# A change to a kernel

A Trainium2 kernel in raw Bass. Each change is traced through the code before it is run; then its result is given, and at the end why.

## The inputs

From the reference program:

~~~python
kernel_name = 'mk_flamingo_gated_d4_seqx_r8_2d7bed'
~~~

The reference program's inputs, by name, type and shape:

~~~text
x: float32 [128, 64, 128]
ctx_1024: float32 [128, 64, 128]
mask_BxS2_bf0: bool [128, 64]
g_xattn: float32 [4]
g_ffn: float32 [4]
L0_xattn_Wq: float32 [128, 8]
L0_xattn_bq: float32 [8]
L0_xattn_Wout: float32 [128, 128]
L0_xattn_bout: float32 [128]
L0_ffn_rhs: float32 [128, 128]
L1_xattn_Wq: float32 [128, 128]
L1_xattn_bq: float32 [128]
L1_xattn_Wk: float32 [128, 128]
L1_xattn_bk: float32 [128]
L1_xattn_Wv: float32 [128, 128]
L1_xattn_bv: float32 [128]
L1_xattn_Wo: float32 [128, 128]
L1_xattn_bo: float32 [128]
L1_ffn_weight: float32 [128, 128]
L2_ffn_w_gate: float32 [512, 128]
L2_ffn_w_up: float32 [512, 128]
L2_ffn_w_down: float32 [128, 512]
L3_xattn_Wq: float32 [128, 128]
L3_xattn_bq: float32 [128]
L3_xattn_Wk: float32 [128, 128]
L3_xattn_bk: float32 [128]
L3_xattn_Wv: float32 [128, 128]
L3_xattn_bv: float32 [128]
L3_xattn_Wo: float32 [128, 128]
L3_xattn_bo: float32 [128]
L3_ffn_q_w: float32 [1024, 128]
L3_ffn_k_w: float32 [1024, 128]
L3_ffn_v_w: float32 [64, 128, 128]
L3_ffn_o_w: float32 [64, 128, 128]
L3_ffn_sel_v_w: float32 [64, 128]
L3_ffn_sel_o_w: float32 [64, 128]
L3_ffn_route_scale: float32 [1]
~~~

## The kernel

This version passes the check below. Parts that the changes do not touch are left out, as marked.

~~~python
from contextlib import ExitStack, contextmanager
import numpy as np
import concourse.bass as bass
from concourse import mybir
ALU = mybir.AluOpType
ACT = mybir.ActivationFunctionType
F32 = mybir.dt.float32
F32R = mybir.dt.float32r
BF16 = mybir.dt.bfloat16
U8 = mybir.dt.uint8
AX = mybir.AxisListType
P = 128
B, S, D = 128, 64, 128
TILES = B * S // P
# ... lines 15 to 17 left out
SH, SE = 8, 8
# ... lines 19 to 23 left out
def straight(stages, bufs=2, tiles=TILES):
    for t in range(tiles + max(lag for lag, _ in stages)):
        for lag, step in stages:
            if 0 <= t - lag < tiles:
                step(t - lag, (t - lag) % bufs, (t - lag) // bufs)
def first(i, n):
    return isinstance(i, int) and i < n
def wait_alone(eng, *waits):
    if not all(isinstance(value, int) for _, value in waits):
        for _, value in waits:
            eng.lower_val(value)
        eng.wait_ge(waits[0][0], 1)
    for sem, value in waits:
# ... lines 37 to 39 left out
    ident = np.eye(P, dtype=np.float32)
# ... lines 41 to 63 left out
class Core:
# ... lines 65 to 69 left out
    def scope(self):
        outer, self.stack = self.stack, ExitStack()
        outer_sems, self.scope_sems = self.scope_sems, []
        try:
            with self.stack:
                yield
                if self.scope_sems:
                    self.nc.clear_and_free_semaphores(self.scope_sems)
                    self.nc.all_engine_barrier()
        finally:
            self.stack, self.scope_sems = outer, outer_sems
    def sb(self, name, shape, dt=F32):
        return self.stack.enter_context(self.nc.sbuf_tensor(name, list(shape), dt))
    def psum(self, name, shape, dt=F32):
        bank = 1024 if dt == BF16 else 512
        size = int(np.prod(shape[1:]))
        t = self.stack.enter_context(self.nc.psum_tensor("ps_" + name, [P, -(-size // bank) * bank], dt))
        view = t[0:shape[0], 0:size]
        if len(shape) == 3:
            view = view.rearrange("p (a b) -> p a b", a=shape[1])
        if len(shape) == 4:
            view = view.rearrange("p (a b c) -> p a b c", a=shape[1], b=shape[2])
        return view
    def sem(self, name):
        self.scope_sems.append(self.nc.alloc_semaphore(name=name))
        return self.scope_sems[-1]
    def sems(self, prefix, *names):
        return {n: self.sem(f"{prefix}_{n}") for n in names}
def col(ap1d):
    return ap1d.rearrange("(p a) -> p a", a=1)
def on_all(ap1d, n):
    return ap1d.rearrange("(a n) -> a n", a=1).broadcast_to([P, n])
# ... lines 102 to 107 left out
        C[name] = k.sb("c_" + name, shape)
    C["gates"] = k.sb("gates", [P, 8])
    C["ones"] = k.sb("ones", [P, P])
    C["ident16"] = k.sb("ident16", [P, P], BF16)
    C["minus_half"] = k.sb("minus_half", [P, 1])
    raw = k.sb("gates_raw", [P, 8])
# ... lines 114 to 116 left out
        def _(sp):
            for name in ("ident", "half_heads", "quarter_heads", "half_mask"):
                sp.dma_start(C[name][:], A["c_" + name]).then_inc(q["loaded"], 16)
            sp.dma_start(raw[:, 0:4], on_all(A["g_xattn"], 4)).then_inc(q["loaded"], 16)
            sp.dma_start(raw[:, 4:8], on_all(A["g_ffn"], 4)).then_inc(q["loaded"], 16)
        @block.scalar
        def _(act):
            act.wait_ge(q["loaded"], 96)
            act.activation(C["gates"][:], raw[:], ACT.Tanh).then_inc(q["tanh"], 1)
        @block.vector
        def _(dve):
            dve.memset(C["ones"][:], 1.0).then_inc(q["set"], 1)
            dve.memset(C["minus_half"][:], -0.5).then_inc(q["set"], 1)
            dve.wait_ge(q["loaded"], 96)
            dve.tensor_copy(C["ident16"][:], C["ident"][:]).then_inc(q["set"], 1)
def turn(k, prefix, pairs, ident, dt, scales=None):
    nc = k.nc
    with k.scope():
        ps = [k.psum(f"{prefix}_ps{n}", [P, P], dt) for n in range(2)]
# ... lines 136 to 138 left out
            def _(pe):
                for n, (_, src) in enumerate(pairs):
                    if n >= 2:
                        pe.wait_ge(q["kept"], n - 1)
                    pe.transpose(ps[n % 2][:], src, ident).then_inc(q["turned"], 1)
            @block.vector
            def _(dve):
                for n, (dst, _) in enumerate(pairs):
                    dve.wait_ge(q["turned"], n + 1)
                    dve.tensor_copy(dst, ps[n % 2][:]).then_inc(q["kept"], 1)
# ... lines 149 to 187 left out
        small = {n: k.sb("l0_" + n, [P, 4, N]) for n in ("var", "rstd", "nmr")}
# ... lines 189 to 205 left out
            def at(g, s, r):
                if g % U == U - 1:
                    step(g // U, g // U % 2)
# ... lines 209 to 224 left out
            def _(pool):
                def rstd(g, s, r):
                    pool.wait_ge(q["var_eps"], g + 1)
                    if g >= 4:
                        pool.wait_ge(q["xhat"], N * (g - 3))
                    pool.tensor_tensor(small["rstd"][:, s], small["var"][:, s], C["minus_half"][:].broadcast_to([P, N]),
                                       ALU.pow).then_inc(q["rstd"], 1)
                straight([(0, rstd)], 4, groups)
# ... lines 233 to 343 left out
        small = k.sb("lag_small", [P, 4])
# ... lines 345 to 351 left out
        ps_w = [k.psum(f"lag_w{n}", [P, D]) for n in range(2)]
        ps_o = [k.psum(f"lag_o{n}", [P, TILES, 4]) for n in range(2)]
# ... lines 354 to 392 left out
            def _(act):
                act.preload_act_table(ACT.Exp)
                act.wait_ge(q["d"], MAX_KNOWN)
                act.activation(w2[:, 1], corr[:], ACT.Exp, bias=small[:, 0:1]).then_inc(q["exp"], 1)
# ... lines 397 to 427 left out
                    link(dve.tensor_scalar(OUT0[:, half], ps_o[half], bout[:], C["gates"][:, 0:1],
                                           ALU.add, ALU.mult))
def prepare_weights(k, A, W):
# ... lines 431 to 444 left out
    C = W["C"]
    NB = 1 + 4 + 4 + 4
    with k.scope():
        raw = k.sb("pq_raw", [P, NB, P])
# ... lines 449 to 464 left out
        ps_w = k.psum("pa_turn", [P, 4, D])
# ... lines 466 to 518 left out
                link(dve.tensor_scalar(diag[:], C["ident"][:], amax[:, 1:2], C["gates"][:, 4:5], ALU.mult, ALU.mult))
# ... lines 520 to 537 left out
                    dve.tensor_scalar(bv_wide[:, n], C["ones"][:], bv[:, n:n + 1], None, ALU.mult).then_inc(q["wide"], 1)
                dve.wait_ge(q["turned"], 1)
                for n, m in enumerate("qkvo"):
                    dve.tensor_copy(W[f"at1_{m}"][:], ps_w[:, n]).then_inc(q["kept"], 1)
# ... lines 542 to 547 left out
                    dve.tensor_scalar(W[f"at{layer}_bias"][:], bo[:, n], gate, None, ALU.mult).then_inc(q["scaled"], 1)
                    dve.tensor_scalar(W[f"at{layer}_o"][:], W[f"at{layer}_o"][:], gate, None, ALU.mult).then_inc(q["scaled"], 1)
# ... lines 550 to 586 left out
        for lag, step in steps:
            if 0 <= slot - lag < count:
                step(slot - lag, (slot - lag) % GROUP_BUFS)
def feed_forward_int(k, A, C, W, X, layer, OUT0):
# ... lines 591 to 593 left out
    N, NB = GROUP, GROUP_BUFS
# ... lines 595 to 600 left out
        small = {n: k.sb(f"{name}_{n}", [P, NB, N]) for n in ("var", "rstd", "nmr", "amax", "scale", "inv", "out_scale")}
# ... lines 602 to 742 left out
def softmax_attention(k, A, C, W, X, CT, layer, out=None):
    nc = k.nc
    W = {n: W[f"at{layer}_{n}"] for n in ("q", "k", "v", "o", "bias", "bq", "bk")}
# ... lines 746 to 750 left out
    last = lambda v: min(v, TILES)
    with k.scope():
        stats = k.sb(name + "_stats", [P, 2 * N, 6])
        mv = k.sb(name + "_mv", [P, 4, N, 2])
        small = {n: k.sb(f"{name}_{n}", [P, 4, N]) for n in ("var", "rstd", "nmr")}
# ... lines 756 to 767 left out
        if masked:
            causal = k.sb(name + "_causal", [P, S])
            padding = k.sb(name + "_padding", [P, TILES, S], U8)
            mask = k.sb(name + "_mask", [P, TILES, S])
# ... lines 772 to 783 stand in the diff
        def by_group(step):
            def at(i, s, r):
                if i % N == N - 1:
                    step(i // N, i // N % 4)
            return at
# ... lines 789 to 792 left out
        with nc.Block() as block:
            @block.sync
            def _(sp):
# ... lines 796 to 801 left out
                def store(i, s, r):
# ... lines 803 to 809 left out
            def _(pool):
# ... lines 811 to 819 left out
                def centre(i, s, r):
# ... lines 821 to 832 left out
                stages = [(10, centre)] if masked else []
                straight(stages + [(7, add_bias), (1, by_group(rstd)), (8, widen)], NS)
            @block.vector
            def _(dve):
                for s in range(NS):
                    dve.tensor_copy(val_wide[:, s, :, :, HD], C["half_mask"][:].unsqueeze(1).broadcast_to([P, HEADS, 2]))\
                        .then_inc(q["ones"], 1)
                def build_mask(i, s, r):
                    if i % CHUNK == 0:
                        if i == 0:
                            dve.wait_ge(q["consts"], 48)
                        dve.scalar_tensor_tensor(out=mask[:, i:i + CHUNK], in0=padding[:, i:i + CHUNK], scalar=NEG,
                                                 in1=causal[:].unsqueeze(1).broadcast_to([P, CHUNK, S]),
                                                 op0=ALU.mult, op1=ALU.min).then_inc(q["mask"], 1)
                def final(i, s, r):
                    dve.wait_ge(q["out"], i + 1)
                    dve.wait_ge(q["biased"], i + 1)
                    dve.tensor_tensor(tile_of(X, i), out_ps, tile_of(X, i), ALU.add).then_inc(q["x"], 1)
                def normalise(i, s, r):
                    dve.wait_ge(q["pv"], i + 1)
# ... lines 853 to 856 left out
                    dve.tensor_tensor(heads_out[:, s].rearrange("p (h d) -> p h d", h=HEADS), pv[:, :, 0:HD],
                                      rsum[:, s].unsqueeze(2).broadcast_to([P, HEADS, HD]), ALU.mult)\
                        .then_inc(q["heads"], 1)
                def read_scores(i, s, r):
# ... lines 861 to 871 left out
                def centre(i, s, r):
# ... lines 873 to 881 left out
                def place_values(i, s, r):
# ... lines 883 to 890 left out
                def negated_mean(g, s):
# ... lines 892 to 896 left out
                def moments(i, s, r):
                    dve.bn_stats(stats[:, i % (2 * N)], X[:, i]).then_inc(q["stats"], 1)
                def aggregate(i, s, r):
                    dve.wait_ge(q["stats"], i + 1)
                    dve.bn_aggr(mv[:, i // N % 4, i % N], stats[:, i % (2 * N)]).then_inc(q["moments"], 1)
# ... lines 902 to 909 stand in the diff
                act.preload_act_table(ACT.Exp)
                def norm(i, s, r):
# ... lines 912 to 915 left out
                    act.activation(xhat[:, s], X[:, i], ACT.Identity, bias=small["nmr"][:, g, i % N:i % N + 1],
                                   scale=small["rstd"][:, g, i % N:i % N + 1]).then_inc(q["xhat"], 1)
                def keep_heads(i, s, r):
                    act.wait_ge(q["h_turned"], i + 1)
                    if i >= NS:
                        act.wait_ge(q["out"], i - NS + 1)
                    act.activation(heads_T[:, s], ps_a[:, 1], ACT.Copy).then_inc(q["h_kept"], 1)
                def keep_probs(part):
                    def step(i, s, r):
                        act.wait_ge(q["p_turned"], 2 * i + part + 1)
                        if i >= NS:
                            act.wait_ge(q["pv"], i - NS + 1)
                        act.activation(probs_T[:, s, part * HALF // 2:(part + 1) * HALF // 2], ps_t, ACT.Copy)\
                            .then_inc(q["p_kept"], 1)
# ... lines 930 to 941 left out
                def keep_x(i, s, r):
# ... lines 943 to 945 left out
                    act.activation(xT[:, s], ps_a[:, 0], ACT.Copy).then_inc(q["xT"], 1)
                straight([(13, keep_heads), (8, keep_q), (11, keep_probs(0)), (6, norm), (11, keep_probs(1)), (7, keep_x),
                          (10, exp)], NS)
            @block.tensor
            def _(pe):
# ... lines 951 to 958 stand in the diff
                    pe.wait_ge(q["heads"], i + 1)
# ... lines 960 to 973 stand in the diff
                                          probs_T[:, s, j, b * S:(b + 1) * S],
# ... lines 975 to 978 left out
                    def step(i, s, r):
                        pe.wait_ge(q["exp"], i + 1)
                        if 2 * i + part:
                            pe.wait_ge(q["p_kept"], 2 * i + part)
                        for n in range(HALF // 2):
                            j = part * HALF // 2 + n
                            m = pe.transpose(ps_t[:, n], probs[:, s, 2 * j:2 * j + 2].rearrange("p h k -> p (h k)"),
                                             C["ident"][:])
                        m.then_inc(q["p_turned"], 1)
# ... lines 988 to 1013 left out
                def turn_x(i, s, r):
                    pe.wait_ge(q["xhat"], i + 1)
                    if i:
# ... lines 1017 to 1022 stand in the diff
def retention(k, A, C, X):
# ... lines 1024 to 1027 left out
    with k.scope():
# ... lines 1029 to 1032 left out
        small = {n: k.sb("re_" + n, [P, 4, N]) for n in ("var", "rstd", "nmr")}
# ... lines 1034 to 1047 left out
        ps_o = [k.psum(f"re_o{n}", [P, D]) for n in range(2)]
# ... lines 1049 to 1053 left out
        def by_group(step):
            def at(i, s, r):
                if i % N == N - 1:
                    step(i // N, i // N % 4, i // N % 2)
            return at
# ... lines 1059 to 1154 left out
                    dve.scalar_tensor_tensor(out=X[:, i], in0=ps_o[s % 2], scalar=C["gates"][:, 2:3], in1=X[:, i],
                                             op0=ALU.mult, op1=ALU.add).then_inc(q["x"], 1)
# ... lines 1157 to 1181 left out
                    def step(g, s, b):
                        act.wait_ge(q["q_turned"], g + 1)
                        if g >= 2:
                            act.wait_ge(q["scores"], N * (g - 1))
                        for j in range(lo, lo + HALF // 2):
                            act.activation(q_wide[:, b, :, j], ps_q, ACT.Copy, scale=C["half_heads"][:, j:j + 1])\
                                .then_inc(q["wide"], 1)
# ... lines 1189 to 1251 left out
def feed_forward_gated(k, A, C, W, X):
# ... lines 1253 to 1255 left out
    with k.scope():
# ... lines 1257 to 1277 left out
        def by_group(step):
            def at(i, s, r):
                if i % N == N - 1:
                    step(i // N, i // N % NG, i // N % 2)
            return at
        with nc.Block() as block:
# ... lines 1284 to 1371 left out
            def _(act):
# ... lines 1373 to 1396 left out
                def normalise(g, s, b):
# ... lines 1398 to 1413 left out
            def _(pe):
# ... lines 1415 to 1435 left out
                def turn_x(g, s, b):
# ... lines 1437 to 1439 left out
                    for n in range(N):
                        m = pe.transpose(ps_x[:, n], x_shifted[:, b, n], C["ident"][:])
# ... lines 1442 to 1511 stand in the diff
    if kind == "v":
        if not first(t, 2):
            return "o", t - 2, h + SH - back
        return None if t == 0 else ("v", 0, h + SH - back)
    if isinstance(t, int) and t == TILES - 1:
        return "o", t - 1, h + SH - back
# ... lines 1518 to 1525 stand in the diff
        xT = k.sb("sw_xT", [P, 2, P])
        xT_high = k.sb("sw_xT_high", [P, 2, P], F32R)
        xT_low = k.sb("sw_xT_low", [P, 2, P], F32R)
# ... lines 1529 to 1536 left out
        ctx_low = k.sb("sw_ctx_low", [P, 2, SH, 2, S], F32R)
        scaled = k.sb("sw_scaled", [P, 4, HALF_E, P])
        v_part = k.sb("sw_v_part", [P, SH, 2, P])
        v_pair = k.sb("sw_v_pair", [P, 2, 2, P])
        v = k.sb("sw_v", [P, SH, P])
        o_part = k.sb("sw_o_part", [P, 2, 2, P])
        o_rest = k.sb("sw_o_rest", [P, HALF_E, P])
        o_pair = k.sb("sw_o_pair", [P, 2, 2, P])
# ... lines 1545 to 1556 left out
        ps_a = [k.psum(f"sw_a{n}", [P, HALF_E, P]) for n in range(2)]
        ps_w = [k.psum(f"sw_w{n}", [P, 512]) for n in range(2)]
        ps_s = k.psum("sw_s", [P, SH, S])
        ps_m = k.psum("sw_m", [P, 2, P])
        q = k.sems("sw", *LN_SEMS, "place", "zeros", "x_turned", "xT", "xT_high", "xT_low", "logits", "decays",
                   "ranked", "u", "uT", "scores", "top", "shift", "exp", "p_turned", "p_kept", "rsum",
                   "ctx", "ctx_high", "ctx_low", "v", "v_paired", "o_first", "o_added", "o_paired", "o_half", "y")
        a_made = {n: k.sem("sw_a_made_" + n) for n in "vo"}
        d_made = {n: k.sem("sw_d_made_" + n) for n in "vo"}
        d_mixed = {n: k.sem("sw_d_mixed_" + n) for n in "vo"}
        a_scaled = {n: k.sem("sw_a_scaled_" + n) for n in "vo"}
        pooled = {n: k.sem("sw_pooled_" + n) for n in "vo"}
# ... lines 1569 to 1577 stand in the diff
                def fetch(i, s, rd):
                    if not first(i, 2):
                        sp.wait_ge(q["xhat"], i - 1)
                    tile_in(x[:, s], i).then_inc(x_loaded[s], 16)
                def fetch_residual(i, s, rd):
                    if not first(i, 2):
                        sp.wait_ge(d_mixed["o"], 32 * (i - 2) + 1)
                    tile_in(x_res[:, s], i).then_inc(res_loaded[s], 16)
# ... lines 1586 to 1592 stand in the diff
            def _(pool):
                def rstd(i, s, rd):
# ... lines 1595 to 1602 left out
                    def step(i, s, rd):
                        u = SH * i + h
                        pool.wait_ge(a_scaled["v"], 4 * u + 4)
                        pool.wait_ge(d_mixed["v"], 4 * u + 4)
                        pool.tensor_tensor(v_pair[:, h % 2], v_part[:, h], scaled[:, h % 4, 2:4], ALU.add)\
                            .then_inc(pooled["v"], 1)
                        pool.wait_ge(pooled["v"], u + 1)
                        if h == 0 and not first(i, 1):
                            pool.wait_ge(q["ctx"], 2 * i)
                        pool.tensor_tensor(v[:, h], v_pair[:, h % 2, 0], v_pair[:, h % 2, 1], ALU.add).then_inc(q["v"], 1)
                    return step
                def add_o(h):
                    def step(i, s, rd):
                        if h == 0:
                            return
# ... lines 1618 to 1624 stand in the diff
                            pool.wait_ge(q["o_half"], u + 1)
                            pool.tensor_tensor(o_rest[:, 2:4], scaled[:, 0, 2:4], scaled[:, 1, 2:4], ALU.add)\
                                .then_inc(pooled["o"], 2)
                        else:
                            pool.wait_ge(pooled["o"], u)
                            pool.tensor_tensor(o_rest[:, 0:2], o_rest[:, 0:2], scaled[:, h % 4, 0:2], ALU.add)\
                                .then_inc(q["o_half"], 1)
                            pool.wait_ge(q["o_half"], u + 1)
# ... lines 1633 to 1635 left out
                def finish(i, s, rd):
                    pool.wait_ge(pooled["o"], SH * i + SH)
                    pool.wait_ge(d_mixed["o"], 32 * i + 32)
                    pool.tensor_tensor(o_pair[:, 0], o_rest[:, 0:2], o_rest[:, 2:4], ALU.add).then_inc(q["o_paired"], 1)
                    pool.wait_ge(q["o_paired"], 2 * i + 1)
                    pool.tensor_tensor(o_pair[:, 1], o_pair[:, 0], o_part[:, s], ALU.add).then_inc(q["o_paired"], 1)
                    pool.wait_ge(q["o_paired"], 2 * i + 2)
# ... lines 1643 to 1651 stand in the diff
                def scale(kind, h):
                    gates = gate_v if kind == "v" else gate_o
# ... lines 1654 to 1659 stand in the diff
                        if before is not None:
                            act.wait_ge(pooled[before[0]], SH * before[1] + before[2] + 1)
                        for e in range(HALF_E):
                            act.activation(scaled[:, h % 4, e], ps_a[h % 2][:, e], ACT.Copy,
                                           scale=gates[:, s, h, HALF_E + e:HALF_E + e + 1]).then_inc(a_scaled[kind], 1)
# ... lines 1665 to 1685 left out
                    def step(i, s, rd):
                        act.wait_ge(q["u"], 2 * i + n + 1)
                        if n == 0 and not first(i, 1):
                            act.wait_ge(q["scores"], i)
                        act.activation(uT[:, 4 * n:4 * n + 4], ps_w[n].rearrange("p (h t) -> p h t", h=4), ACT.Copy)\
                            .then_inc(q["uT"], 1)
                    return step
                def keep_ctx(b):
                    def step(i, s, rd):
                        act.wait_ge(q["ctx"], 2 * i + b + 1)
                        if b == 0 and not first(i, 2):
                            act.wait_ge(d_made["o"], SH * (i - 1))
                        act.activation(ctx_high[:, s, :, b], ps_w[b].rearrange("p (h t) -> p h t", h=SH), ACT.Copy)\
                            .then_inc(q["ctx_high"], 1)
                    return step
                def exp_scores(i, s, rd, lo):
                    act.wait_ge(q["shift"], i + 1)
                    if lo == 0 and not first(i, 2):
                        act.wait_ge(q["p_turned"], 2 * (i - 1))
# ... lines 1705 to 1721 stand in the diff
                    def step(i, s, rd):
                        ln_moment(dve, q, L, x[:, s], i, s, (x_loaded[s], 16 * rd + 16), n)
                    return step
                def norm(i, s, rd):
                    ln_xhat(dve, q, L, x[:, s], i, s, q["x_turned"])
                def sums(n):
                    def step(i, s, rd):
                        dve.wait_ge(q["exp"], SH * i + SH) if n == 0 else dve.wait_ge(q["rsum"], 3 * i + n)
                        if n == 0:
                            ins = dve.reciprocal(rsum[:, 0], total[:, s])
                        elif n == 1:
                            ins = dve.tensor_tensor(rsum[:, 1], rsum[:, 0], norm16[:, s, SH:], ALU.mult)
                        else:
                            ins = dve.tensor_tensor(gate_o[:, s], chosen[:, s, SH:],
                                                    rsum[:, 1].unsqueeze(2).broadcast_to([P, SH, SE]), ALU.mult)
                        ins.then_inc(q["rsum"], 1)
                    return step
                def mix(kind, h, half):
                    gates = gate_v if kind == "v" else gate_o
# ... lines 1741 to 1764 left out
                def route(n):
                    def step(i, s, rd):
                        ops = [
# ... lines 1768 to 1781 left out
                            lambda: dve.tensor_tensor(r["sel"][:], r["sel1"][:], r["sel2"][:], ALU.add),
                            lambda: dve.tensor_tensor(chosen[:, s], r["p"][:], r["sel"][:], ALU.mult),
                            lambda: dve.tensor_tensor(rm["sum"][:], rm["m1"][:], rm["m2"][:], ALU.add),
# ... lines 1785 to 1788 left out
                            lambda: dve.tensor_tensor(gate_v[:, s], chosen[:, s, 0:SH],
                                                      norm16[:, s, 0:SH].unsqueeze(2).broadcast_to([P, SH, SE]), ALU.mult),
                        ]
# ... lines 1792 to 1797 stand in the diff
                            dve.wait_ge(a_scaled["v"], 32 * (i - 1))
                        ops[n]().then_inc(q["ranked"], 1)
                    return step
                def low_ctx(b):
                    def step(i, s, rd):
                        dve.wait_ge(q["ctx_high"], 2 * i + b + 1)
                        dve.tensor_tensor(ctx_low[:, s, :, b], ps_w[b].rearrange("p (h t) -> p h t", h=SH),
                                          ctx_high[:, s, :, b].bitcast(F32), ALU.subtract).then_inc(q["ctx_low"], 1)
# ... lines 1806 to 1817 left out
                between = {
                    "v": [[], [], [(2, sums(0))], [(2, sums(1))], [(2, sums(2))], [], *R[0:5], R[5] + R[6], R[7],
                          R[8] + R[9], R[10], R[11]],
                    "o": [R[12], R[13] + R[14], R[15] + R[16], [(1, peak)], [(1, shifts)], R[17], R[18],
# ... lines 1822 to 1831 stand in the diff
                def unit(kind, h):
# ... lines 1833 to 1841 stand in the diff
                            lhs = {n: c[:, s, h].rearrange("p b t -> p (b t)") for n, c in (("high", ctx_high), ("low", ctx_low))}
                        w = W[kind]
                        for bank, experts, freed, made in ((ps_a[h % 2], slice(HALF_E, SE), a_scaled, a_made[kind]),
                                                           (ps_d[h % 2], slice(0, HALF_E), d_mixed, d_made[kind])):
                            waits = ready + ([] if before is None else [(freed[before[0]], n)])
                            ready = []
# ... lines 1848 to 1853 left out
                def turn_x(i, s, rd):
# ... lines 1855 to 1857 left out
                    pe.transpose(ps_m[:, 0], L["xhat"][:, s], C["ident"][:]).then_inc(q["x_turned"], 1)
                def turn_probs(i, s, rd, lo):
                    wait_alone(pe, (q["exp"], SH * i + SH))
                    for h in range(lo, lo + 4):
                        for b in range(2):
                            t = slice(b * S, (b + 1) * S)
# ... lines 1864 to 1876 stand in the diff
                                          start=True, stop=True)
                        m.then_inc(q["u"], 1)
# ... lines 1879 to 1890 left out
                def scores(i, s, rd):
                    waits = [(q["uT"], 2 * i + 2)]
                    if not first(i, 1):
                        waits.append((q["p_kept"], i))
                    wait_alone(pe, *waits)
                    for b in range(2):
# ... lines 1897 to 1902 stand in the diff
                stages += [vs[5], (1, pair_keys(1)), vs[6], vs[7], os[0], (1, scores), os[1], (2, context)]
                stages += os[2:]
                straight(stages)
def program(nc, A, out):
    k = Core(nc)
    C, W = {}, {}
# ... lines 1909 to 1930 left out
def kernel(**inputs):
# ... lines 1932 to 1934 left out
    arrays, A = {}, {}
# ... lines 1936 to 1940 left out
    for name, a in arrays.items():
        A[name] = nc.dram_tensor("in_" + name, a.shape, mybir.dt.from_np(a.dtype), kind="ExternalInput").ap()
# ... lines 1943 to 1948 left out
~~~

## The check

Each version is built for the chip and then run in the instruction-level simulator with its race detector on. The run must end, and the outputs must be finite and agree with the reference within bounds. A version can fail by a data race, a semaphore race, a deadlock, NaN or inf, wrong values, a read of memory that it has not written, or a refusal by the build. The simulator fills memory that was never written with NaN and refuses most reads of bytes that still belong to an earlier tile.

## Change 1, to the kernel above

~~~diff
--- before.py
+++ after.py
@@ -772,12 +772,12 @@
             raw = k.sb(name + "_raw", [P, NS, HEADS, S])
         ps_s = k.psum(name + "_scores", [P, 4, 512])[:, :, 0:QUARTER * S].rearrange("p r (j s) -> p r j s", j=QUARTER)
         ps_t = k.psum(name + "_turned", [P, HALF // 2, P])
-        ps_a = k.psum(name + "_a", [P, 2, P])
+        ps_a = k.psum(name + "_a", [P, 3, P])
         ps_qkv = k.psum(name + "_qkv", [P, 3, P])
         ps_v = ps_qkv[:, 2]
         ps_o = k.psum(name + "_o", [P, 512])
         pv = ps_o[:, 0:HEADS * (HD + 1)].rearrange("p (h d) -> p h d", h=HEADS)
-        out_ps = ps_o[:, 256:256 + D]
+        out_ps = ps_a[:, 2]
         q = k.sems(name, "stats", "moments", "var_eps", "rstd", "nmr", "xhat", "consts", "x_turned", "xT", "proj", "qT", "keyT",
                    "key", "val", "ones", "scores", "mask", "masked", "top", "centred", "exp", "p_turned", "p_kept", "pv",
                    "rsum", "heads", "h_turned", "h_kept", "out", "x", "biased", "stored")
@@ -902,8 +902,8 @@
                 def variance(g, s):
                     dve.wait_ge(q["moments"], N * g + N)
                     dve.tensor_scalar(small["var"][:, s], mv[:, s, :, 1], EPS, None, ALU.add).then_inc(q["var_eps"], 1)
-                stages = [(10, read_scores), (14, final), (10, centre), (2, by_group(negated_mean)), (0, moments),
-                          (1, aggregate), (1, by_group(variance)), (8, place_values), (12, normalise)]
+                stages = [(10, read_scores), (10, centre), (14, final), (2, by_group(negated_mean)), (0, moments),
+                          (1, aggregate), (1, by_group(variance)), (12, normalise), (8, place_values)]
                 straight(([(7, build_mask)] if masked else []) + stages, NS)
             @block.scalar
             def _(act):
@@ -951,8 +951,7 @@
                 pe.wait_ge(q["ones"], NS)
                 def output(i, s, r):
                     pe.wait_ge(q["h_kept"], i + 1)
-                    pe.wait_ge(q["heads"], last(i + 2))
-                    if i == TILES - 1:
+                    if i:
                         pe.wait_ge(q["x"], i)
                     pe.matmul(out_ps, heads_T[:, s], W["o"][:], start=True, stop=True).then_inc(q["out"], 1)
                 def turn_heads(i, s, r):
@@ -960,14 +959,13 @@
                     pe.wait_ge(q["xT"], last(i + 6))
                     if i + 6 > TILES:
                         pe.wait_ge(q["h_kept"], i)
+                        pe.wait_ge(q["x"], i - 1)
                     pe.transpose(ps_a[:, 1], heads_out[:, s], C["ident"][:]).then_inc(q["h_turned"], 1)
                 def weigh(i, s, r):
                     pe.wait_ge(q["p_kept"], 2 * i + 2)
                     pe.wait_ge(q["val"], i + 1)
-                    if i >= 2:
-                        pe.wait_ge(q["x"], i - 1)
-                    elif i == 1:
-                        pe.wait_ge(q["heads"], 1)
+                    if i:
+                        pe.wait_ge(q["heads"], i)
                     for j in range(HALF):
                         for b in range(2):
                             m = pe.matmul(ps_o[b * S:(b + 1) * S, 2 * j * (HD + 1):2 * (j + 1) * (HD + 1)],
@@ -1017,6 +1015,8 @@
                         pe.wait_ge(q["xT"], i)
                     if i >= 6:
                         pe.wait_ge(q["h_kept"], i - 5)
+                    if i >= 7:
+                        pe.wait_ge(q["x"], i - 6)
                     pe.transpose(ps_a[:, 0], xhat[:, s], C["ident"][:]).then_inc(q["x_turned"], 1)
                 straight([(13, turn_heads), (14, output), (8, project), (11, turn_probs(0)), (12, weigh), (11, turn_probs(1)),
                           (7, turn_x), (9, scores)], NS)
@@ -1442,70 +1442,8 @@
                     m.then_inc(q["x_turned"], 1)
                 straight([(11, gate_up), (15, turn_h), (16, down), (6, by_group(turn_x))], 8)
 HALF_E = SE // 2
-RANK = 20
-def prepare_switch(k, A, C):
-    nc = k.nc
-    W = {}
-    for n in ("v", "o"):
-        W[n] = {part: k.sb(f"sw_{n}_{part}", [P, SH, SE, P], F32R) for part in ("high", "low")}
-    W["pair"] = k.sb("sw_pair", [P, SH, P])
-    W["sel"] = k.sb("sw_sel", [P, P])
-    W["route"] = k.sb("sw_route", [P, 2, SH])
-    with k.scope():
-        raw = k.sb("swp_raw", [P, 2, SH, P])
-        sel = k.sb("swp_sel", [P, P])
-        staged = k.sb("swp_staged", [P, 3, 2, SE, P])
-        rs = k.sb("swp_rs", [P, 1])
-        ps = [k.psum(f"swp_pair{n}", [P, 4, P]) for n in range(2)]
-        ps_sel = k.psum("swp_sel", [P, P])
-        q = k.sems("swp", "small", "pair_ps", "sel_ps", "kept", "high", "low")
-        weights_in = [k.sem(f"swp_weights_in{n}") for n in range(SH)]
-        with nc.Block() as block:
-            @block.sync
-            def _(sp):
-                for n, m in enumerate(("q_w", "k_w")):
-                    sp.dma_start(raw[:, n], A[f"L3_ffn_{m}"].rearrange("(h p) d -> p h d", p=P)).then_inc(q["small"], 16)
-                for n, m in enumerate(("sel_v_w", "sel_o_w")):
-                    sp.dma_start(sel[n * S:(n + 1) * S], A[f"L3_ffn_{m}"]).then_inc(q["small"], 16)
-                sp.dma_start(rs[:], on_all(A["L3_ffn_route_scale"], 1)).then_inc(q["small"], 16)
-                for h in range(SH):
-                    if h >= 3:
-                        sp.wait_ge(q["low"], 2 * (h - 2))
-                    for m, n in enumerate(("v", "o")):
-                        src = A[f"L3_ffn_{n}_w"][h * SE:(h + 1) * SE].rearrange("e i o -> i e o")
-                        sp.dma_start(staged[:, h % 3, m], src).then_inc(weights_in[h], 16)
-            @block.tensor
-            def _(pe):
-                pe.wait_ge(q["small"], 80)
-                for h in range(SH):
-                    m = pe.matmul(ps[h // 4][:, h % 4], raw[:, 1, h], raw[:, 0, h], start=True, stop=True)
-                m.then_inc(q["pair_ps"], 1)
-                pe.transpose(ps_sel, sel[:], C["ident"][:]).then_inc(q["sel_ps"], 1)
-            @block.scalar
-            def _(act):
-                act.preload_act_table(ACT.Exp)
-                for h in range(SH):
-                    act.wait_ge(weights_in[h], 32)
-                    for m, n in enumerate(("v", "o")):
-                        act.activation(W[n]["high"][:, h], staged[:, h % 3, m], ACT.Copy).then_inc(q["high"], 1)
-            @block.vector
-            def _(dve):
-                dve.wait_ge(q["pair_ps"], 1)
-                for n in range(2):
-                    dve.tensor_copy(W["pair"][:, 4 * n:4 * n + 4], ps[n]).then_inc(q["kept"], 1)
-                dve.wait_ge(q["sel_ps"], 1)
-                dve.tensor_copy(W["sel"][:], ps_sel).then_inc(q["kept"], 1)
-                ones = C["ones"][:, 0:SH]
-                dve.tensor_scalar(W["route"][:, 0], ones, rs[:], None, ALU.mult).then_inc(q["kept"], 1)
-                dve.tensor_scalar(W["route"][:, 1], ones, rs[:], C["gates"][:, 7:8], ALU.mult, ALU.mult)\
-                    .then_inc(q["kept"], 1)
-                for h in range(SH):
-                    for m, n in enumerate(("v", "o")):
-                        dve.wait_ge(q["high"], 2 * h + m + 1)
-                        dve.tensor_tensor(W[n]["low"][:, h], staged[:, h % 3, m], W[n]["high"][:, h].bitcast(F32),
-                                          ALU.subtract)\
-                            .then_inc(q["low"], 1)
-    return W
+RANK, ROUTED = 20, 18
+POOL_SPLITS = (1, 4, 6)
 def unit_before(kind, t, h, back):
     if h >= back:
         return kind, t, h - back
@@ -1518,8 +1456,15 @@
     return "v", t + 1, h + SH - back
 def switch_attention(k, A, C, x_in, out):
     nc = k.nc
-    W = prepare_switch(k, A, C)
+    W = {}
     with k.scope():
+        for n in ("v", "o"):
+            W[n] = {part: k.sb(f"sw_{n}_{part}", [P, SH, SE, P], F32R) for part in ("high", "low")}
+        W["pair"] = k.sb("sw_pair", [P, SH, P])
+        W["sel"] = k.sb("sw_sel", [P, P])
+        W["route"] = k.sb("sw_route", [P, 2, SH])
+        route_scale = k.sb("sw_route_scale", [P, 1])
+        spare = k.sb("sw_spare", [P, HALF_E, P])
         L = ln_buffers(k, "sw")
         x = k.sb("sw_x", [P, 2, P])
         x_res = k.sb("sw_x_res", [P, 2, P])
@@ -1569,9 +1514,36 @@
         x_loaded = [k.sem(f"sw_x_loaded{n}") for n in range(2)]
         res_loaded = [k.sem(f"sw_res_loaded{n}") for n in range(2)]
         stored = [k.sem(f"sw_stored{n}") for n in range(2)]
+        raw_pair = scaled[:].rearrange("p (m a) e d -> p m (a e) d", m=2)
+        raw_sel = y[:, 0]
+        raw_v = [v_part[:, 0:4].rearrange("p h b d -> p (h b) d"), v_part[:, 4:8].rearrange("p h b d -> p (h b) d"), v[:],
+                 scaled[:, 0:2].rearrange("p a e d -> p (a e) d"), scaled[:, 2:4].rearrange("p a e d -> p (a e) d")]
+        raw_o = [o_part[:].rearrange("p a b d -> p (a b) d"), o_pair[:].rearrange("p a b d -> p (a b) d"), o_rest[:],
+                 spare[:]]
+        prep = k.sems("sw_prep", "keys", "small", "pair_ps", "sel_ps", "kept", "route")
+        raw_in = {n: [k.sem(f"sw_raw_in_{n}{h}") for h in range(len(raw))] for n, raw in (("v", raw_v), ("o", raw_o))}
+        high = {n: k.sem("sw_high_" + n) for n in "vo"}
+        low = {n: k.sem("sw_low_" + n) for n in "vo"}
+        low_pool = k.sem("sw_low_pool")
+        def o_half(w, p):
+            return w[:, p // 2, p % 2 * HALF_E:(p % 2 + 1) * HALF_E]
+        def low_v_done(h):
+            if h in POOL_SPLITS:
+                return low_pool, POOL_SPLITS.index(h) + 1
+            return low["v"], h + 1 - sum(p < h for p in POOL_SPLITS)
+        def only_first(step):
+            def at(i, s, rd):
+                if i == 0:
+                    step()
+            return at
         with nc.Block() as block:
             @block.sync
             def _(sp):
+                for n, m in enumerate(("q_w", "k_w")):
+                    sp.dma_start(raw_pair[:, n], A[f"L3_ffn_{m}"].rearrange("(h p) d -> p h d", p=P)).then_inc(prep["keys"], 16)
+                for n, m in enumerate(("sel_v_w", "sel_o_w")):
+                    sp.dma_start(raw_sel[n * S:(n + 1) * S], A[f"L3_ffn_{m}"]).then_inc(prep["small"], 16)
+                sp.dma_start(route_scale[:], on_all(A["L3_ffn_route_scale"], 1)).then_inc(prep["small"], 16)
                 sp.dma_start(place[:], A["c_place"].rearrange("p (g e) -> p g e", e=SE)).then_inc(q["place"], 16)
                 def tile_in(dst, i):
                     return sp.dma_start(dst, x_in[bass.ds(i, 1)].rearrange("a p d -> (a p) d"))
@@ -1586,7 +1558,24 @@
                 def store(i, s, rd):
                     sp.wait_ge(q["y"], i + 1)
                     sp.dma_start(out[bass.ds(i, 1)].rearrange("a p d -> (a p) d"), y[:, s]).then_inc(stored[s], 16)
-                straight([(0, fetch), (2, fetch_residual), (4, store)])
+                def fetch_v():
+                    for h in range(SH):
+                        if h == 3:
+                            sp.wait_ge(prep["pair_ps"], 1)
+                        if h >= 5:
+                            sp.wait_ge(*low_v_done(h - 5))
+                        src = A["L3_ffn_v_w"][h * SE:(h + 1) * SE].rearrange("e i o -> i e o")
+                        sp.dma_start(raw_v[h % 5], src).then_inc(raw_in["v"][h % 5], 16)
+                def fetch_o(lo, hi):
+                    def step():
+                        for p in range(lo, hi):
+                            if p >= 4:
+                                sp.wait_ge(low["o"], p - 3)
+                            src = A["L3_ffn_o_w"][p * HALF_E:(p + 1) * HALF_E].rearrange("e i o -> i e o")
+                            sp.dma_start(raw_o[p % 4], src).then_inc(raw_in["o"][p % 4], 16)
+                    return step
+                straight([(0, fetch), (1, only_first(fetch_v)), (1, only_first(fetch_o(0, 4))), (2, fetch_residual),
+                          (2, only_first(fetch_o(4, 10))), (3, only_first(fetch_o(10, 16))), (4, store)])
                 for s in range(2):
                     sp.wait_ge(stored[s], 16 * TILES // 2)
             @block.gpsimd
@@ -1618,7 +1607,9 @@
                         u = SH * i + h
                         pool.wait_ge(a_scaled["o"], 4 * u + 4)
                         if h == 1:
-                            if not first(i, 1):
+                            if i == 0:
+                                pool.wait_ge(low["o"], 2 * SH)
+                            else:
                                 pool.wait_ge(q["o_paired"], 2 * i)
                             pool.tensor_tensor(o_rest[:, 0:2], scaled[:, 0, 0:2], scaled[:, 1, 0:2], ALU.add)\
                                 .then_inc(q["o_half"], 2)
@@ -1643,9 +1634,15 @@
                     if not first(i, 2):
                         pool.wait_ge(stored[s], 16 * rd)
                     pool.tensor_tensor(y[:, s], o_pair[:, 1, 0], o_pair[:, 1, 1], ALU.add).then_inc(q["y"], 1)
+                def low_v(h):
+                    def step():
+                        pool.wait_ge(high["v"], h + 1)
+                        pool.tensor_tensor(W["v"]["low"][:, h], raw_v[h % 5], W["v"]["high"][:, h].bitcast(F32), ALU.subtract)\
+                            .then_inc(low_pool, 1)
+                    return only_first(step)
                 stages = [(2, add_v(0)), (2, add_v(1)), (1, low_x), (4, finish)] + [(2, add_v(h)) for h in range(2, SH)]
                 stages += [(3, add_o(h)) for h in range(6)] + [(0, rstd)] + [(3, add_o(h)) for h in range(6, SH)]
-                straight(stages)
+                straight(stages + [(1, low_v(h)) for h in POOL_SPLITS])
             @block.scalar
             def _(act):
                 act.preload_act_table(ACT.Exp)
@@ -1654,6 +1651,9 @@
                     def step(i, s, rd):
                         u = SH * i + h
                         act.wait_ge(a_made[kind], u + 1)
+                        if i == 0 and h == 0 and kind == "v":
+                            act.wait_ge(*low_v_done(4))
+                            act.wait_ge(*low_v_done(7))
                         if h == 0:
                             act.wait_ge(q["ranked"], RANK * i + RANK) if kind == "v" else act.wait_ge(q["rsum"], 3 * i + 3)
                         before = unit_before(kind, i, h, 4)
@@ -1705,17 +1705,53 @@
                     for h in range(lo, lo + 2):
                         act.activation(probs[:, s, h], ps_s[:, h], ACT.Exp, bias=shift[:, s, h:h + 1],
                                        scale=float(P) ** -0.5, accum_out=total[:, s, h:h + 1]).then_inc(q["exp"], 1)
+                def round_v(h):
+                    def step():
+                        act.wait_ge(raw_in["v"][h % 5], 16 * (h // 5) + 16)
+                        act.activation(W["v"]["high"][:, h], raw_v[h % 5], ACT.Copy).then_inc(high["v"], 1)
+                    return only_first(step)
+                def round_o(p):
+                    def step():
+                        act.wait_ge(raw_in["o"][p % 4], 16 * (p // 4) + 16)
+                        act.activation(o_half(W["o"]["high"], p), raw_o[p % 4], ACT.Copy).then_inc(high["o"], 1)
+                    return only_first(step)
                 exps = [(1, lambda i, s, rd, lo=lo: exp_scores(i, s, rd, lo)) for lo in range(0, SH, 2)]
                 vs, os = ([(lag, scale(kind, h)) for h in range(SH)] for kind, lag in (("v", 2), ("o", 3)))
                 stages = vs[:2] + [(1, keep_x)] + vs[2:4] + [(1, exp_logits), (2, keep_probs)] + vs[4:6]
                 stages += [(1, keep_u(0)), vs[6], (1, keep_u(1)), vs[7]] + os[:3] + [(2, keep_ctx(0)), os[3], exps[0]]
                 stages += [os[4], (2, keep_ctx(1)), os[5], exps[1], os[6], exps[2], os[7], exps[3]]
-                straight(stages)
+                stages = [step for st in stages for step in
+                          ([st, (2, round_o(vs.index(st))), (3, round_o(SH + vs.index(st)))] if st in vs else [st])]
+                straight(stages + [(1, round_v(h)) for h in range(SH)])
             @block.vector
             def _(dve):
                 dve.memset(zeros[:], 0.0).then_inc(q["zeros"], 1)
                 dve.wait_ge(q["zeros"], 1)
                 dve.wait_ge(q["place"], 16)
+                dve.wait_ge(prep["small"], 48)
+                ones = C["ones"][:, 0:SH]
+                dve.tensor_scalar(W["route"][:, 0], ones, route_scale[:], None, ALU.mult).then_inc(prep["route"], 1)
+                dve.tensor_scalar(W["route"][:, 1], ones, route_scale[:], C["gates"][:, 7:8], ALU.mult, ALU.mult)\
+                    .then_inc(prep["route"], 1)
+                dve.wait_ge(prep["sel_ps"], 1)
+                dve.tensor_copy(W["sel"][:], ps_m[:, 1]).then_inc(prep["kept"], 1)
+                def keep_pairs():
+                    dve.wait_ge(prep["pair_ps"], 1)
+                    for n in range(2):
+                        dve.tensor_copy(W["pair"][:, 4 * n:4 * n + 4], ps_w[n].rearrange("p (h t) -> p h t", h=4))\
+                            .then_inc(prep["kept"], 1)
+                def low_v(h):
+                    def step():
+                        dve.wait_ge(high["v"], h + 1)
+                        dve.tensor_tensor(W["v"]["low"][:, h], raw_v[h % 5], W["v"]["high"][:, h].bitcast(F32), ALU.subtract)\
+                            .then_inc(low["v"], 1)
+                    return only_first(step)
+                def low_o(p):
+                    def step():
+                        dve.wait_ge(high["o"], p + 1)
+                        dve.tensor_tensor(o_half(W["o"]["low"], p), raw_o[p % 4], o_half(W["o"]["high"], p).bitcast(F32),
+                                          ALU.subtract).then_inc(low["o"], 1)
+                    return only_first(step)
                 def wide(ap):
                     return ap.unsqueeze(2).broadcast_to([P, 2 * SH, SE])
                 def front(n):
@@ -1792,6 +1828,9 @@
                         assert len(ops) == RANK
                         if n == 0:
                             dve.wait_ge(q["decays"], i + 1)
+                        elif n == ROUTED and i == 0:
+                            dve.wait_ge(prep["route"], 2)
+                            dve.wait_ge(q["ranked"], RANK * i + n)
                         else:
                             dve.wait_ge(q["ranked"], RANK * i + n)
                         if n == RANK - 1 and not first(i, 2):
@@ -1822,10 +1861,13 @@
                           [(2, low_ctx(0))], [(0, front(0))], R[19] + [(0, front(1))], [(0, front(2))],
                           [(2, low_ctx(1))], [], [], [], []],
                 }
-                stages = [(1, norm)]
+                stages = [(1, norm), (1, only_first(keep_pairs))]
                 for kind in "vo":
                     for n, side in enumerate(between[kind]):
                         stages += [mixes[kind, n // 2][n % 2], *side]
+                        if kind == "v" and n % 2:
+                            stages += [(2, low_o(n // 2)), (3, low_o(SH + n // 2))]
+                stages += [(1, low_v(h)) for h in range(SH) if h not in POOL_SPLITS]
                 straight(stages)
             @block.tensor
             def _(pe):
@@ -1833,9 +1875,9 @@
                     def step(i, s, rd):
                         before = unit_before(kind, i, h, 2)
                         n = None if before is None else 4 * (SH * before[1] + before[2] + 1)
-                        ready = []
+                        ready = [low_v_done(h) if kind == "v" else (low["o"], 2 * h + 2)] if i == 0 else []
                         if h == 0:
-                            ready = [(q["xT_low"], i + 1)] if kind == "v" else [(q["ctx_low"], 2 * i + 2)]
+                            ready.append((q["xT_low"], i + 1) if kind == "v" else (q["ctx_low"], 2 * i + 2))
                         if kind == "v":
                             lhs = {"high": xT_high[:, s], "low": xT_low[:, s]}
                         else:
@@ -1864,13 +1906,17 @@
                             m = pe.matmul(ps_s[t, h], probs[t, s, h], C["ident"][t, t], start=True, stop=True)
                     m.then_inc(q["p_turned"], 1)
                 def logits(i, s, rd):
+                    if i == 0:
+                        pe.wait_ge(prep["kept"], 1)
                     pe.wait_ge(q["xT_high"], i + 1)
                     pe.matmul(ps_m[:, 1], xT[:, s], W["sel"][:], start=True, stop=True).then_inc(q["logits"], 1)
                 def pair_keys(n):
                     def step(i, s, rd):
-                        if not first(i, 2):
+                        if i == 0:
+                            pe.wait_ge(prep["kept"], 2 + n)
+                        elif not first(i, 2):
                             pe.wait_ge(q["ctx_low"], 2 * (i - 2) + n + 1)
-                        elif i == 1:
+                        else:
                             pe.wait_ge(q["uT"], 1 + n)
                         for h in range(4):
                             m = pe.matmul(ps_w[n][:, h * P:(h + 1) * P], W["pair"][:, 4 * n + h], xT[:, s],
@@ -1897,6 +1943,13 @@
                         t = slice(b * S, (b + 1) * S)
                         m = pe.matmul(ps_s[t], xT[:, s, t], uT[:, :, t], start=True, stop=True)
                     m.then_inc(q["scores"], 1)
+                pe.wait_ge(prep["small"], 48)
+                pe.transpose(ps_m[:, 1], raw_sel, C["ident"][:]).then_inc(prep["sel_ps"], 1)
+                pe.wait_ge(prep["keys"], 32)
+                for h in range(SH):
+                    m = pe.matmul(ps_w[h // 4][:, h % 4 * P:(h % 4 + 1) * P], raw_pair[:, 1, h], raw_pair[:, 0, h],
+                                  start=True, stop=True)
+                m.then_inc(prep["pair_ps"], 1)
                 vs, os = ([(lag, unit(kind, h)) for h in range(SH)] for kind, lag in (("v", 2), ("o", 3)))
                 turns = [(2, lambda i, s, rd, lo=lo: turn_probs(i, s, rd, lo)) for lo in (0, 4)]
                 stages = vs[:2] + [(1, turn_x), turns[0], vs[2], turns[1], (1, logits), vs[3], vs[4], (1, pair_keys(0))]
~~~

### Trace

1. The diff, in order.
 - `ps_a` grows from 2 to 3 sections of 128 fp32 (1024 to 1536 B, still one 2 KiB bank). `out_ps` moves from `ps_o` to `ps_a[:, 2]`.
 - DVE attention stages are reordered: `final` after `centre`, `normalise` before `place_values`.
 - PE `output` drops `heads >= last(i+2)` and waits on `x >= i` for every i > 0.
 - `turn_heads` gains `x >= i-1` in the tail. `weigh` waits on `heads >= i` instead of `x`. `turn_x` gains `x >= i-6`.
 - `prepare_switch` is removed. `RANK, ROUTED = 20, 18` and `POOL_SPLITS = (1, 4, 6)` appear.
 - Weight preparation moves into `switch_attention`, borrowing `scaled`, `v_part`, `v`, `o_part`, `o_pair`, `o_rest`, `y`, plus new `spare` and the semaphores `prep`, `raw_in`, `high`, `low`, `low_pool`.
 - SP, Pool, ACT, DVE and PE each gain first-trip steps and waits for them.

2. `ps_a` as a bank. The `psum` helper rounds to 512 fp32, so 3 × 128 = 384 stays in one bank. That bank now has three PE writers (`turn_x` section 0, `turn_heads` section 1, `output` section 2), ACT readers (`keep_x`, `keep_heads`) and a DVE reader (`final`). The Trainium skill's PSUM page says two engines must be kept apart by bank and quadrant, not by address. All of these span 128 partitions, so disjoint columns do not separate them.

3. Is `turn_x` apart from the others? At slot t it runs tile i = t-7. Its wait `h_kept >= i-5` = t-12 covers heads tile t-13, the one turned in that slot. Its new `x >= i-6` = t-13 covers `final` of tile t-14, the one output in that slot. Both readers are finished before it writes, and `xT >= i` covers the previous `keep_x`.

4. Is `turn_heads(i)` apart? It waits `xT >= last(i+6)`, covering the last `turn_x` (tile i+5 in the slot before). While `turn_x` still runs, that step already waited for older `keep_heads` and `final`. When it stops, `if i + 6 > TILES` adds `h_kept >= i` and `x >= i-1`. For i = 59, `turn_x` of tile 64 would have been the missing one, but slot 71's `turn_x` also does not exist; tile 63 ran at slot 70. At slot 72 the condition 65 > 64 holds and the waits stand. For i = 58 (slot 71), `turn_x(63)` at slot 70 had waited `x >= 57` and `h_kept >= 58`, so that is sound too.

5. Is `output(i)` apart from `keep_heads`? The PE list is `[(13, turn_heads), (14, output), ...]`. At slot t = i+14, `turn_heads(i+1)` is issued immediately before `output(i)`. The waits of `output(i)` are `pe.wait_ge(q["h_kept"], i + 1)` and `pe.wait_ge(q["x"], i)`. The first covers `keep_heads` only through tile i.

6. First trip: slot 14. `turn_heads(1)` raises `h_turned` to 2. ACT `keep_heads(1)` waits `h_turned >= 2`, then executes `act.activation(heads_T[:, s], ps_a[:, 1], ACT.Copy)`. PE then meets `output(0)`, which needs `h_kept >= 1`, long met by tile 0, and has no `x` wait at i = 0. Its matmul writes `ps_a[:, 2]`. The ACT read and the PE write touch the same bank and all four quadrants, with `h_kept >= 2` required by nobody.

7. Could `keep_heads` be held instead? Its only other wait is `if i >= NS: out >= i - NS + 1`. For it to wait on the output of tile i-1, NS would have to be 1. NS is not printed, but `place_values` fills the value slots at lag 8 and `weigh` uses them at lag 12, so a single slot would not carry this pipeline. With NS of 2 or more, `keep_heads(1)` has no `out` wait. The ACT read is therefore unordered.

8. Middle trip: slot 34. `turn_heads(21)`, then `output(20)` with `h_kept >= 21` and `x >= 20`. `keep_heads(21)` raises `h_kept` to 22 and reads at the same time. `x >= 20` refers to `final(19)` and says nothing about it. At the last, slot 77, `output(63)` has no `turn_heads(64)` beside it, and `h_kept >= 64` covers all. So 63 of 64 trips are exposed. In the earlier version `out_ps` lay in `ps_o`, where the removed `heads >= last(i+2)` kept the matmul off the next tile's DVE read. No wait of that kind is given for the new bank.

9. `ps_o` now holds only `pv`. `weigh(i)` waits `heads >= i`, so `normalise(i-1)` has read it. DVE order: `final` at lag 14 needs `out`, which needs `h_kept` of the same tile at lag 13, so the DVE reorder makes no cycle with the printed PE waits.

10. Switch part, fetches. SP `fetch_v` waits `pair_ps` before h = 3, since `raw_v[3]` lies in `scaled`, which holds the key weights. For h = 5, 6, 7 it waits low splits 0, 1, 2: `(low["v"],1)`, `(low_pool,1)`, `(low["v"],2)`. DVE issues 0, 2, 3, 5, 7, so low["v"] 2 is split 2, as counted. `fetch_o(4, 10)` at slot 2 needs `low["o"]` up to 6; DVE emits `low_o(0..7)` in slot 2. No cycle appears there.

11. Borrowed buffers. `raw_v[1]` is `v_part[:, 4:8]`, read by Pool's `low_v(6)`. DVE's mixing of v head 4 presumably writes `v_part[:, 4]`; the new guards in ACT's `scale` are `low_v_done(4)` = (low_pool, 2) and `low_v_done(7)` = (low["v"], 5), neither naming `low_pool` 3, and of the splits PE unit 4 names only `low_pool` 2. The body of `mix` is left out, so this stays a second suspicion.

12. `scaled` as `raw_v[3]`, `raw_v[4]`: splits 3 and 4 are the last readers. DVE's fifth (split 7) follows split 3, and `low_pool` 2 is split 4, so `scale` is guarded. `o_rest` and `o_pair` as raw o are guarded on Pool by `low["o"] >= 16` in `add_o(1)`. `W["route"]` is covered by `prep["route"] >= 2` at op 18. The mass of other waits is consistent.

13. Weighing: the certain fault is `output(i)` against `keep_heads(i+1)` in the `ps_a` bank, which no wait orders on any schedule and which comes before the switch layer. The `v_part` question is later and less certain. The forecast is a race by PSUM bank conflict.

Verdict before the run: it fails with a data race (chance of passing: 13 in 100).

### Result

The version failed with a data race.

~~~text
PsumBankConflict: PSUM bank conflict (core 0): Activation READ(ps_at1_a) and the earlier PE WRITE(ps_at1_a) both use PSUM bank 5, partitions 0-31, and nothing orders them: the earlier instruction is PE instruction #656 and engine Activation is only synchronized with PE instructions through #655.
Prior Instruction I-6279 :  PE Matmult wait:S[at1_h_kept]>=1 out=[dt.float32@ps_at1_a_set+256:[[512, 128], [1, 128]]] in=[dt.float32@w1_o_set:[[128, 128], [1, 128]], dt.float32@at1_heads_T_set:[[512, 128], [1, 128]]] start_tensor_calc=True stop_tensor_calc=True tile_size=(128, 128) tile_position=(0, 0)  update:S[at1_out]++1
Current Instruction I-4767 : ACT Activation wait:S[at1_h_turned]>=2 out=[dt.float32@at1_heads_T_set+128:[[512, 128], [1, 128]]] in=[dt.float32@ps_at1_a_set+128:[[512, 128], [1, 128]], 0, 1, 0] func=ActivationFunctionType.Copy  update:S[at1_h_kept]++1
~~~

## Trying a fix

Steps 5 and 6 found this: `I-6279` is `output(0)`, waiting only for `at1_h_kept` 1; `I-4767` is `keep_heads(1)`, waiting for `at1_h_turned` 2. `output(i)` needs `h_kept` i+2, capped. Step 11 leaves a doubt whether split 6's Pool read of `v_part` is guarded against DVE.

~~~diff
--- before.py
+++ after.py
@@ -951,5 +951,5 @@
                 pe.wait_ge(q["ones"], NS)
                 def output(i, s, r):
-                    pe.wait_ge(q["h_kept"], i + 1)
+                    pe.wait_ge(q["h_kept"], last(i + 2))
                     if i:
                         pe.wait_ge(q["x"], i)
@@ -1744,4 +1744,6 @@
                     def step():
                         dve.wait_ge(high["v"], h + 1)
+                        if h == SH - 1:
+                            dve.wait_ge(low_pool, len(POOL_SPLITS))
                         dve.tensor_tensor(W["v"]["low"][:, h], raw_v[h % 5], W["v"]["high"][:, h].bitcast(F32), ALU.subtract)\
                             .then_inc(low["v"], 1)
~~~

`turn_heads(i+1)` precedes `output(i)` on PE, so `keep_heads(i+1)` can finish first and no cycle appears; `last` caps the count at 64. On DVE, split 7 now waits for the third Pool split, which depends on earlier fetches and on nothing behind that wait. The main risk is a second fault in the switch layer, hidden so far, since much of `mix` and the normalisation helpers is left out. Chance of passing: 70 in 100.

The patched version passed the check.

The run confirms the `ps_a` repair, though it was not made on a chip. The wait in `output` cures the fault by placing that matmul after the next tile's `keep_heads`. A wait for `out` in `keep_heads`, plus one for `h_kept` in `final`, would be another place. The hunk in DVE's `low_v` rests on a guess at the left-out body of `mix` and was not tested alone, so its need is unproven.

## Why change 1 failed

The rule that decides is on the Trainium skill's PSUM page: two engines on one bank and quadrant must be ordered, even at disjoint columns and even for two reads. Before the change the output matmul wrote another bank than `keep_heads` read, and in its own bank the waits for `heads` and `x` ordered it against the reads of the vector engine. By that page an overlap raises `PSUM_COLLISION` and mostly returns wrong data to the reader, so the fault is real on a chip wherever the two accesses overlap in time.

The trace in hindsight. The forecast before the first run was right, and step 6 decided it. Its "required by nobody" holds only up to `output(0)`: `turn_x(7)`, issued later in slot 14, does wait for `h_kept >= 2`, too late for that matmul.

Step 7 rested on the unprinted NS. The message's `heads_T` row of 512 elements is four slots of 128, so the `out` wait there starts at tile 4 and asks only for i-3. Step 12's "The mass of other waits is consistent" was asserted, not traced.

Step 9 did not pair `final(i)` with `keep_heads(i+1)`, two reads of the same bank that both could start without waiting for each other. The patched version orders them as well: `output(i)` now comes after `keep_heads(i+1)`, and `final(i)` after `output(i)`.

The doubt of step 11 about `v_part` hung on the unprinted body of `mix`, and it stays open. The patched version adds a wait for `low_pool`, and no run shown reached the switch layer without it, so the pass does not tell whether the wait was needed.

To carry over. When a PSUM result is moved into a bank that other engines already read, pair the accesses of different engines to that bank that share a quadrant, reads against reads and disjoint columns included, and find the wait that orders each pair, especially between neighbouring tiles of a pipeline.
